# A change to a kernel

A Trainium2 kernel in raw Bass for eight cores. Each change is traced through the code before it is run; then its result is given, and at the end why.

## The inputs

From the reference program:

~~~python
kernel_name = 'mk_flamingo_gated_d2_seqx_r4_c56b54'
~~~

The reference program's inputs, by name, type and shape, before any split over the cores:

~~~text
x: float32 [16, 112, 256]
ctx_768: float32 [16, 375, 192]
mask_BxS2_bk0: bool [16, 375]
g_xattn: float32 [2]
g_ffn: float32 [2]
L0_xattn_ln_x_g: float32 [192]
L0_xattn_ln_x_b: float32 [192]
L0_xattn_ln_l_g: float32 [256]
L0_xattn_ln_l_b: float32 [256]
L0_xattn_qn_g: float32 [64]
L0_xattn_kn_g: float32 [64]
L0_xattn_Wq: float32 [256, 256]
L0_xattn_Wkv: float32 [512, 192]
L0_xattn_Wlkv: float32 [512, 256]
L0_xattn_Wo: float32 [256, 256]
L0_xattn_bo: float32 [256]
L0_ffn_gate_query: float32 [16, 256]
L0_ffn_log_temp: float32 []
L0_ffn_w1: float32 [16, 256, 1024]
L0_ffn_b1: float32 [16, 1024]
L0_ffn_w2: float32 [16, 1024, 256]
L0_ffn_b2: float32 [16, 256]
L1_xattn_Wq: float32 [256, 256]
L1_xattn_bq: float32 [256]
L1_xattn_Wk: float32 [192, 256]
L1_xattn_bk: float32 [256]
L1_xattn_Wv: float32 [192, 256]
L1_xattn_bv: float32 [256]
L1_xattn_Wo: float32 [256, 256]
L1_xattn_bo: float32 [256]
L1_ffn_attn_norm_w: float32 [256]
L1_ffn_ffn_norm_w: float32 [256]
L1_ffn_wq: float32 [256, 256]
L1_ffn_wk: float32 [256, 256]
L1_ffn_wv: float32 [256, 256]
L1_ffn_wo: float32 [256, 256]
L1_ffn_router_w: float32 [256, 8]
L1_ffn_w1: float32 [8, 256, 512]
L1_ffn_w3: float32 [8, 256, 512]
L1_ffn_w2: float32 [8, 512, 256]
L1_ffn_freqs_cis: float32 [512, 16]
~~~

## The kernel

This version passes the check below. Parts that the changes do not touch are left out, as marked.

~~~python
from contextlib import ExitStack
import concourse.bass as bass
from concourse import mybir
F32 = mybir.dt.float32
F16 = mybir.dt.float16
U8 = mybir.dt.uint8
ALU = mybir.AluOpType
ACT = mybir.ActivationFunctionType
AX = mybir.AxisListType
CORES = 8
B_ALL = 16
B = B_ALL // CORES
S, D = 112, 256
# ... lines 14 to 16 left out
DC = D // 128
# ... lines 18 to 20 left out
PAD = 32
HG = 128 // PAD
E0, F0, CAP = 16, 1024, 64
SINKHORN = 6
E1, F1, TOP = 8, 512, 2
W0 = D * F0 // 128
W1 = 2 * D
RING, PIECES, STAGES = 4, 2, 4
# ... lines 29 to 38 stand in the diff
NEG = -1e9
MASKED = 1e30
FAR = 2.0 ** 100
COLS, ROWS = {}, {}
for _name, _n in (("lnx_g", 2), ("lnx_b", 2), ("lnl_g", 2), ("lnl_b", 2),
# ... lines 44 to 57 left out
class Chain:
    def __init__(self, eng, sem, base=0):
        self.eng, self.sem, self.base, self.n = eng, sem, base, 0
    def __call__(self, instruction):
        self.n += 1
        instruction.then_inc(self.sem, 1)
        self.eng.wait_ge(self.sem, self.base + self.n)
class Core:
    def __init__(self, nc, inputs, out):
        self.nc, self.inp, self.out = nc, inputs, out
# ... lines 68 to 74 left out
        at = COLS[name][0] + c
        return self.cols[0:parts, at:at + n]
    def row(self, name, c=0, n=None, parts=S):
        at, width = ROWS[name]
        return self.rows[0:parts, at + c:at + c + (width - c if n is None else n)]
class Stage:
    def __init__(self, core, name):
        self.core, self.nc, self.name, self.stack = core, core.nc, name, ExitStack()
# ... lines 83 to 87 left out
    def sb(self, name, shape, dt=F32):
        return self.stack.enter_context(self.nc.sbuf_tensor(f"{self.name}_{name}", shape, dt))
    def bank(self, name, dt=F32, cols=512):
        return self.stack.enter_context(self.nc.psum_tensor(f"{self.name}_{name}", [128, cols], dt))
    def sem(self, name):
        self.core.spent.append(self.nc.alloc_semaphore(name=f"{self.name}_{name}"))
        return self.core.spent[-1]
def after(eng, sem, value):
    if not (isinstance(value, int) and value <= 0):
        eng.wait_ge(sem, value)
# ... lines 98 to 128 left out
def xa0_banks():
# ... lines 130 to 136 left out
    for n, event in enumerate(e for e in XA0_PE if e not in banks):
# ... lines 138 to 142 left out
def l0_xattn_stage(core):
    nc, inp = core.nc, core.inp
    def keep(name, shape, dt=F32):
        return core.stack.enter_context(nc.sbuf_tensor(name, shape, dt))
    core.stored = core.stack.enter_context(nc.semaphore("stored"))
    core.x = keep("x_tokens", [S, B, D])
    core.x_sums = keep("x_sums", [S, B, 6])
    core.ident = keep("ident", [128, 128])
    core.cols = keep("cols", [128, NCOLS])
    core.rows = keep("rows", [128, NROWS])
    core.half = keep("minus_half", [128, 64])
    core.identh = keep("ident_half", [128, 128], F16)
# ... lines 155 to 162 stand in the diff
    core.ctx = core.w0_stack.enter_context(nc.sbuf_tensor("ctx", [CP, B, CT, CD], F32))
    core.cT1 = core.w0_stack.enter_context(nc.sbuf_tensor("xa1_cT", [CF, B, 2, 2, C], F16))
    core.w1kv = core.w_staged[0:CF, STAGES - 1, 0:2 * W1].rearrange("p (c n) -> p c n", c=2)
    core.w1_hi, core.w1_lo = (core.w_first[0:CF, RING - 1, z, 0:2 * W1].rearrange("p (c n) -> p c n", c=2) for z in range(2))
    with Stage(core, "xa0") as st:
# ... lines 168 to 200 left out
        (x_in, rows_in, cols_in, ident_in, wkv_in, wl_in, wo_in, mask_in, gate_ready, half_ready, stats, var_ready,
# ... lines 202 to 205 left out
         hT_ready, wo_written, x_updated, gate_query_in, gates_in, gains_in) = (st.sem(n) for n in
# ... lines 207 to 213 left out
        core.first_in = [st.sem(f"first_in{n}") for n in range(STAGES)]
        core.second_in = [st.sem(f"second_in{n}") for n in range(RING)]
        core.high = {engine: st.sem(f"high_{engine}") for engine in ("act", "dve")}
        core.low = st.sem("low")
        core.w1_in, core.w1_hi_ready, core.w1_lo_ready, core.rT_written, core.rT_hi, core.rT_lo = (
            st.sem(n) for n in "w1_in w1_hi_ready w1_lo_ready rT_written rT_hi rT_lo".split())
        kT_ready = (kT_act, kT_dve)
        pT_ready = {"act": pT_act, "dve": pT_dve}
        at = xa0_at
# ... lines 223 to 239 left out
        with nc.Block() as block:
            @block.sync
            def _(sp):
# ... lines 243 to 246 left out
                sp.dma_start(core.ident[:], inp["ident"]).then_inc(ident_in, 16)
                sp.dma_start(wkv[:], inp["w0kv"].rearrange("(c p) n -> p c n", p=CF)).then_inc(wkv_in, 16)
                context(1)
                sp.dma_start(wl[:], inp["w0l"].rearrange("(c p) n -> p c n", p=128)).then_inc(wl_in, 16)
# ... lines 251 to 254 left out
                sp.dma_start(core.w1kv, inp["w1kv"].rearrange("(c p) n -> p c n", p=CF)).then_inc(core.w1_in, 16)
# ... lines 256 to 258 left out
                sp.dma_start(wo[:], inp["w0o"].rearrange("(c p) n -> p c n", p=128)).then_inc(wo_in, 16)
# ... lines 260 to 267 left out
            def _(pool):
# ... lines 269 to 281 left out
                pool.tensor_tensor(core.w1_lo, core.w1kv, core.w1_hi, ALU.subtract).then_inc(core.w1_lo_ready, 1)
# ... lines 283 to 285 left out
            def _(dve):
# ... lines 287 to 296 left out
                for what, b, j in XA0_DVE:
# ... lines 298 to 303 left out
                    if what == "cn":
                        dve.wait_ge(rstd_ready, 2 if b == 0 else 4)
                        for t in range(CT):
                            dve.tensor_scalar(cn[:, b, t, :], ctx[:, b, t, :], cmom[:, b, t, 0:1], crstd[:, b, t:t + 1],
                                              ALU.subtract, ALU.mult).then_inc(cn_ready, 1)
# ... lines 309 to 324 left out
                    if what == "xn":
# ... lines 326 to 330 left out
                        dve.tensor_scalar(xn[:, b, :], core.x[:, b, :], xmom[:, b, 0:1], xrstd[:, b:b + 1],
                                          ALU.subtract, ALU.mult).then_inc(xn_ready, 1)
# ... lines 333 to 415 left out
                    if what == "rT":
                        dve.wait_ge(core.rT_hi, at("rT", b, j))
                        dve.tensor_tensor(core.cT1[:, b, j, 1, :], bank_of("rT", b, j)[0:CF, 0:C], core.cT1[:, b, j, 0, :],
                                          ALU.subtract).then_inc(core.rT_lo, 1)
                    if what == "wo":
# ... lines 421 to 426 left out
                        dve.scalar_tensor_tensor(out=xn[:, b, :], in0=bank_of("wo", b, 0)[0:S, 0:D], scalar=core.gate[0:S, 0:1],
                                                 in1=bo[:], op0=ALU.mult, op1=ALU.add).then_inc(x_updated, 1)
                        dve.wait_ge(x_updated, 2 * at("wo", b) - 1)
                        dve.tensor_tensor(core.x[:, b, :], core.x[:, b, :], xn[:, b, :], ALU.add).then_inc(x_updated, 1)
                        dve.wait_ge(x_updated, 2 * at("wo", b))
                        dve.bn_stats(core.x_sums[:, b, :], core.x[:, b, :])
            @block.scalar
            def _(act):
                act.dma_start(core.x[:], inp["x"].rearrange("b s d -> s b d")).then_inc(x_in, 16)
                act.dma_start(core.rows[:, 0:4], inp["rows"][:, 0:4].broadcast_to([128, 4])).then_inc(gates_in, 16)
                act.dma_start(core.cols[:], inp["cols"]).then_inc(cols_in, 16)
# ... lines 438 to 442 left out
                for what, b, j in XA0_ACT:
                    if what == "split":
                        split_high(core, act, EARLY[j])
                    if what == "whigh":
                        act.wait_ge(core.w1_in, 16)
                        act.activation(core.w1_hi, core.w1kv, ACT.Copy).then_inc(core.w1_hi_ready, 1)
# ... lines 449 to 462 left out
                    if what == "kv":
                        act.wait_ge(kv_written, at("kv", b, j))
                        act.activation(kv[:, b, j, :], bank_of("kv", b, j)[0:CP, :], ACT.Copy).then_inc(kv_ready, 1)
# ... lines 466 to 618 left out
def load_second(core, sp, e, used=None):
# ... lines 620 to 623 left out
def wait_split(core, eng, e):
    eng.wait_ge(core.low, (e + 1) * PIECES)
def split_high(core, eng, j, used=None):
    e, p = divmod(j, PIECES)
    at = slice(p * W0 // PIECES, (p + 1) * W0 // PIECES)
# ... lines 629 to 634 left out
def split_low(core, eng, j):
    e, p = divmod(j, PIECES)
    at = slice(p * W0 // PIECES, (p + 1) * W0 // PIECES)
    eng.wait_ge(core.high[HIGH_BY[j]], HIGH_BY[:j + 1].count(HIGH_BY[j]))
    eng.tensor_tensor(core.w_first[:, e % RING, 1, at], core.w_staged[:, e % STAGES, at], core.w_first[:, e % RING, 0, at],
                      ALU.subtract).then_inc(core.low, 1)
# ... lines 641 to 652 left out
    def keep(name, shape, dt=F32):
        return core.xa1_stack.enter_context(core.nc.sbuf_tensor(name, shape, dt, side="right"))
    core.q1, core.q2 = (keep(n, [S, B, H1 // HG, HG * DIAGONAL], F16) for n in ("q1", "q2"))
    core.causal_heads, core.ident_scaled = (keep(n, [S, HG * S], F16) for n in ("causal_heads", "ident_scaled"))
class ContextPrep:
    def __init__(self, core, st, kept):
        nc = core.nc
        def keep(name, shape, dt=F32):
            return core.xa1_stack.enter_context(nc.sbuf_tensor(name, shape, dt, side="right"))
        self.core, self.inp = core, core.inp
        core.k1, core.k2 = (keep(n, [128, B, H1 // HG, C], F16) for n in ("k1", "k2"))
        core.v = keep("v", [CP, B, CT, H1, 2 * VW], F16)
        core.xa1_wq, core.xa1_wo = (keep(n, [128, DC, D]) for n in ("xa1_wq", "xa1_wo"))
        self.khi, self.klo = (kept(n, [128, B, DC, C], F16) for n in ("khi", "klo"))
        self.banks = [st.bank(f"front{n}") for n in range(FRONT_BANKS)]
        core.k_moved = st.sem("k_moved")
        (self.rest_in, self.k_written, self.k_hi, self.k_lo, self.k2_filled, self.v_written, self.v_hi, self.v_lo) = (
            st.sem(n) for n in "rest_in k_written k_hi k_lo k2_filled v_written v_hi v_lo".split())
# ... lines 671 to 674 left out
    def load(self, sp):
        for dst, src in ((self.core.xa1_wq, "w1q"), (self.core.xa1_wo, "w1o")):
            sp.dma_start(dst[:], self.inp[src].rearrange("(c p) n -> p c n", p=128)).then_inc(self.rest_in, 16)
    def terms(self):
        high, low = self.core.w1_hi, self.core.w1_lo
        return [(c, w, z) for c in range(2) for w, z in ((high, 0), (high, 1), (low, 0))]
    def place_keys(self, sp, i):
        first, second = slice(i * PAD, i * PAD + HD1), slice(i * PAD + HD1, (i + 1) * PAD)
# ... lines 683 to 686 left out
    def pe(self, pe, event, part=None):
# ... lines 688 to 692 left out
        bank, cT, terms = self.bank(event), self.core.cT1, self.terms()
# ... lines 694 to 716 left out
    def dve(self, dve, event):
        what, b, j = event
        n, bank = self.at(*event), self.bank(event)
        if what == "k":
            dve.wait_ge(self.k_hi, n)
            dve.scalar_tensor_tensor(out=self.klo[:, b, j, :], in0=bank[:, 0:C], scalar=self.core.col("bk", j),
                                     in1=self.khi[:, b, j, :], op0=ALU.add, op1=ALU.subtract).then_inc(self.k_lo, 1)
        if what == "v":
            dve.wait_ge(self.v_hi, n)
            dve.tensor_tensor(self.core.v[:, b, j, :, VW:VW + HD1], bank[0:CP, 0:D].rearrange("p (h d) -> p h d", d=HD1),
                              self.core.v[:, b, j, :, 0:HD1], ALU.subtract).then_inc(self.v_lo, 1)
def routing_stage(core, keep):
    nc, inp = core.nc, core.inp
    BE = B * E0
    core.norm_hi = keep("norm_hi", [S, B, D], F16)
    core.norm_lo = keep("norm_lo", [S, B, D], F16)
    core.place = keep("place", [S, BE])
    core.gates = keep("gates", [S, BE])
    core.b1 = keep("b1", [128, E0, F0 // 128])
    core.b2 = keep("b2", [128, E0, D])
    with Stage(core, "route") as st:
        core.biases_in = st.sem("biases_in")
# ... lines 739 to 761 left out
        (dve_step, normed, hi_ready, xT_written, xT_act, xT_dve, logits_written, d_ready, e_ready, s_ready, l_ready, t_ready,
         tT_written, um_ready, kernelT_ready, kernel_written, kernel_ready, u_ready, v_ready, vp_written, up_written,
         scaled_ready, affT_written, order_ready, place_written, tscale, var_ready, rstd_ready) = (
            st.sem(n) for n in "dve_step normed hi_ready xT_written xT_act xT_dve logits_written d_ready e_ready s_ready l_ready "
# ... lines 766 to 769 left out
        with nc.Block() as block:
            @block.sync
            def _(sp):
                prep.load(sp)
                sp.dma_start(core.b1[:].rearrange("p e f -> p (e f)"), inp["b1"]).then_inc(core.biases_in, 16)
# ... lines 775 to 788 left out
            def _(dve):
# ... lines 790 to 796 left out
                for b in range(B):
                    dve.tensor_scalar(xn[:, b, :], core.x[:, b, :], moments[:, b, 0:1], rstd[:, b:b + 1],
                                      ALU.subtract, ALU.mult).then_inc(normed, 1)
                dve.wait_ge(xT_written, B)
                dve.tensor_copy(xT[:, 1, :], xTb[1]).then_inc(xT_dve, 1)
                dve.tensor_copy(core.norm_hi[:], xn[:]).then_inc(hi_ready, 1)
                prep.dve(dve, ("k", 0, 0))
                dve.wait_ge(hi_ready, 1)
                dve.tensor_tensor(core.norm_lo[:], xn[:], core.norm_hi[:], ALU.subtract)
                dve.wait_ge(logits_written, 1)
                first = by_batch(logits[0:S, 0:BE])
                step(dve.tensor_reduce(m[:], first, AX.X, ALU.max))
                dve.tensor_tensor(by_batch(d[:]), first, widen(m[:], 2, E0), ALU.subtract).then_inc(d_ready, 1)
# ... lines 810 to 812 left out
                dve.scalar_tensor_tensor(out=by_batch(t[:]), in0=by_batch(d[:]), scalar=invt[:], in1=widen(ln[:], 2, E0),
                                         op0=ALU.mult, op1=ALU.subtract).then_inc(t_ready, 1)
# ... lines 815 to 852 left out
            def _(act):
# ... lines 854 to 856 left out
                act.activation(xT[:, 0, :], xTb[0], ACT.Copy).then_inc(xT_act, 1)
# ... lines 858 to 868 left out
                act.activation(kernel[:], kernelb, ACT.Copy).then_inc(kernel_ready, 1)
# ... lines 870 to 916 left out
def experts0_stage(core, keep):
    nc = core.nc
    FC = F0 // 128
# ... lines 920 to 923 left out
    with Stage(core, "ex0") as st:
# ... lines 925 to 931 left out
        y = st.sb("y", [SLOTS, 2, 2, D], F16)
# ... lines 933 to 935 left out
        yb = st.bank("yb")
        sc = [st.bank(f"sc{b}") for b in range(B)]
        pickTb = [bank[:].bitcast(F16) for bank in sc]
        (const, pick_ready, gat_written, xT_ready, gates_written, slot_gate_ready, pickT_written, pickT_ready,
         hid_written, h_ready, y_written, yf_ready, yhi_ready, ylo_ready, sc_written, x_updated, causal_in) = (st.sem(n) for n in
            "const pick_ready gat_written xT_ready gates_written slot_gate_ready pickT_written pickT_ready "
            "hid_written h_ready y_written yf_ready yhi_ready ylo_ready sc_written x_updated causal_in".split())
        three = ((0, 0), (0, 1), (1, 0))
        with nc.Block() as block:
            @block.sync
            def _(sp):
                for e in range(RING, E0):
                    if e - RING + LOADED_EARLY < E0:
                        load_first(core, sp, e - RING + LOADED_EARLY)
                    load_second(core, sp, e, y_written)
# ... lines 951 to 957 stand in the diff
            @block.gpsimd
            def _(pool):
                for j in range(EARLY.stop, E0 * PIECES):
                    split_low(core, pool, j)
                    if j in ARRAYS_AFTER:
# ... lines 963 to 969 left out
            def _(dve):
                place = core.place[:].rearrange("p (b e) -> p e b", e=E0)
                for first, last in ((0, 1), (1, E0)):
                    n = last - first
                    dve.tensor_tensor(pick[:, first:last, :, :],
                                      core.row("iota").unsqueeze(1).unsqueeze(1).broadcast_to([S, n, B, CAP]),
                                      widen(place[:, first:last, :], 3, CAP), ALU.is_equal).then_inc(pick_ready, 1)
# ... lines 977 to 979 left out
                dve.tensor_tensor(gates16[:, :, 1:2], gates, gates16[:, :, 0:1], ALU.subtract).then_inc(const, 1)
                def outputs(e):
                    dve.wait_ge(y_written, e + 1)
                    dve.tensor_tensor(yf[:, e % 2, :], yb[0:SLOTS, 0:D], core.b2[:, e, :], ALU.add).then_inc(yf_ready, 1)
# ... lines 984 to 1006 left out
                for b in range(B):
                    dve.wait_ge(sc_written, E0)
                    dve.tensor_tensor(core.x[:, b, :], core.x[:, b, :], sc[b][0:S, 0:D], ALU.add).then_inc(x_updated, 1)
                for b in range(B):
                    dve.wait_ge(x_updated, b + 1)
                    dve.bn_stats(core.x_sums[:, b, :], core.x[:, b, :])
            @block.scalar
            def _(act):
# ... lines 1015 to 1024 left out
                for i in range(E0 + 1):
                    if i < E0:
                        for f in range(FC):
                            act.wait_ge(hid_written, FC * i + HALF_F * (f // HALF_F + 1))
# ... lines 1029 to 1046 left out
            def _(pe):
# ... lines 1048 to 1057 left out
                def hidden(e):
# ... lines 1059 to 1061 left out
                    for f in range(FC):
# ... lines 1063 to 1066 left out
                        terms = [(c, a, z) for c in range(DC) for a, z in three]
# ... lines 1068 to 1071 left out
                def outputs(e):
                    pe.wait_ge(core.second_in[e % RING], 16 * (e // RING + 1))
                    pe.wait_ge(h_ready, FC * (e + 1))
# ... lines 1075 to 1080 left out
                    last.then_inc(y_written, 1)
# ... lines 1082 to 1092 left out
                for i in range(E0 + 2):
# ... lines 1094 to 1097 left out
                    if i == 0:
                        pe.wait_ge(const, 2)
                        pe.wait_ge(pick_ready, 2)
                        for e in range(E0):
                            for b in range(B):
                                last = pe.matmul(yb[b * CAP:(b + 1) * CAP, 2 * e:2 * e + 2], pick[:, e, b, :],
# ... lines 1104 to 1110 left out
                            last.then_inc(pickT_written, 1)
                    if 1 <= i <= E0:
                        outputs(i - 1)
                    if i >= 2:
# ... lines 1115 to 1138 stand in the diff
def attention_order():
    fill = {(0, 0): [("cq", 1, 0)], (2, 3): [("cnorm", 0, 0)], (4, 3): [("cnorm", 0, 1)],
            (5, 0): [("chT", 0, 0), ("chT", 0, 1)], (5, 1): [("cwo", 0, 0), ("cwo", 0, 1)], (5, 2): [("sln", 0, 0), ("turns", 0, 0)],
            (6, 1): [("sxr", 0, 0)], (6, 3): [("sx", 0, 0), ("cnorm", 1, 0)], (7, 1): [("sqk", 0, 0), ("sv", 0, 0)],
            (7, 3): [("sturn", 0, 0), ("chT", 1, 0)], (8, 2): [("shalf", 0, 0)],
            (8, 3): [("sq1T", 0, 0), ("skT", 0, 0), ("cnorm", 1, 1), ("chT", 1, 1), ("cwo", 1, 0), ("cwo", 1, 1)]}
# ... lines 1145 to 1147 left out
    order = [("cx", 0, 0), ("cx", 1, 0), ("cq", 0, 0), ("cq1T", 0, 0)] + of(0, "cmax", HG, 0) + of(0, "cmax", HG, 1)
    order += [("cq1T", 0, 1)] + of(0, "cmax", HG, 2) + of(0, "cmax", HG, 3) + of(1, "cmax", HG, 0) + [("cq2T", 0, 0)]
    order += of(1, "cmax", HG, 1) + [("cq1T", 0, 2)] + of(1, "cmax", HG, 2) + of(1, "cmax", HG, 3)
    for g in range(len(groups) + 1):
        order += of(g - 1, "clow", CT, 2) + of(g, "cst", CT, 0) + of(g + 2, "cmax", HG, 0) + of(g + 1, "cq2T")
        order += fill.get((g, 0), []) + of(g, "cst", CT, 1) + of(g, "chigh", CT, 0) + of(g + 2, "cmax", HG, 1)
        order += fill.get((g, 1), []) + of(g, "clow", CT, 0) + of(g, "cst", CT, 2) + of(g, "chigh", CT, 1)
        order += of(g - 1, "cpv", HG, 0) + of(g + 2, "cmax", HG, 2) + of(g, "clow", CT, 1) + of(g - 1, "cpv", HG, 1)
        order += fill.get((g, 2), []) + of(g, "chigh", CT, 2) + of(g + 2, "cmax", HG, 3) + of(g - 1, "cpv", HG, 2)
        order += of(g + 3, "cq1T") + of(g - 1, "cpv", HG, 3) + fill.get((g, 3), [])
    order += [("sln", 1, 0), ("smax", 0, 0), ("sq1T", 0, 1), ("sxr", 1, 0), ("skT", 0, 1), ("sx", 1, 0), ("smax", 0, 1),
              ("sq2T", 0, 0), ("sq1T", 0, 2), ("sqk", 1, 0), ("sst", 0, 0), ("smax", 0, 2), ("sq2T", 0, 1), ("sv", 1, 0),
              ("sturn", 1, 0), ("sst", 0, 1), ("sq2T", 0, 2), ("shalf", 1, 0), ("sq1T", 0, 3), ("smax", 0, 3), ("spv", 0, 0),
              ("sq1T", 1, 0), ("skT", 1, 0), ("sst", 0, 2), ("sq2T", 0, 3), ("smax", 1, 0), ("skT", 1, 1), ("spv", 0, 1),
              ("sq2T", 1, 0), ("sq1T", 1, 1), ("sst", 0, 3), ("smax", 1, 1), ("spv", 0, 2), ("sst", 1, 0), ("sq2T", 1, 1),
              ("sq1T", 1, 2), ("smax", 1, 2), ("spv", 0, 3), ("sst", 1, 1), ("sout", 0, 0), ("sq2T", 1, 2), ("sq1T", 1, 3),
              ("smax", 1, 3), ("shT", 0, 0), ("sst", 1, 2), ("spv", 1, 0), ("swo", 0, 0), ("swo", 0, 1), ("sq2T", 1, 3),
              ("sst", 1, 3), ("spv", 1, 1), ("shn", 0, 0), ("spv", 1, 2), ("srouter", 0, 0), ("spv", 1, 3), ("sout", 1, 0),
# ... lines 1166 to 1168 left out
ATTENTION_BANKS = {"cst": "score", "sx": "score", "skT": "score", "sst": "score", "cmax": "top", "sqk": "top", "smax": "top",
                   "cpv": "out", "spv": "out"}
ATTENTION_BANKS.update({what: "mix" for what in ("cx", "cq", "cq1T", "cq2T", "chT", "cwo", "sq1T", "sq2T", "sv", "shT", "swo",
                                                 "shn", "srouter")})
BANK_COUNT = {"score": 2, "top": 2, "out": 1, "mix": 3}
def bank_event(what, b, j):
    if what in ("cwo", "swo"):
        return what, b, 0
    if what == "cpv":
        return what, b, j - j % (H1 // 2)
    if what == "spv":
# ... lines 1180 to 1189 stand in the diff
    NC = H1 // HG
    W = HG * S
    wq, wo, k1, k2, v = core.xa1_wq, core.xa1_wo, core.k1, core.k2, core.v
    q1, q2, causal_heads, ident_scaled = core.q1, core.q2, core.causal_heads, core.ident_scaled
    core.base = keep("base", [S, B, D])
    core.hT = keep("hT", [128, 2, DC, B * S], F16)
    core.logits = keep("logits", [S, B, E1])
    with Stage(core, "at") as st:
        s_wqk, s_wv = st.sb("s_wqk", [128, DC, 2 * D]), st.sb("s_wv", [128, DC, D])
        s_wo, router = st.sb("s_wo", [128, DC, D]), st.sb("router", [128, DC, E1])
        freqs, cosr, sinr = (st.sb(n, [S, HD1]) for n in ("freqs", "cosr", "sinr"))
        kk, sv = st.sb("kk", [S, B, 2, H1 * PAD], F16), st.sb("sv", [S, B, H1, VW])
# ... lines 1202 to 1208 left out
        q1T, q2T = (st.sb(n, [128, 4, W], F16) for n in ("q1T", "q2T"))
# ... lines 1210 to 1223 left out
        (weights_in, freqs_in, zeroed, ones_made, sums_ready, stats, var_ready, rstd_ready, const, normed, xT_written, xT_ready,
         q_written, q_step, q_ready, q1T_written, q1T_ready, max_written, m_ready, q2T_written, q2T_ready, st_written,
         probs_ready, ph_ready, pl_dve, pl_pool, pv_written, norm_step, heads_ready, hT_written, hT_ready, wo_written,
         x_updated) = (st.sem(n) for n in
# ... lines 1228 to 1231 left out
        (s_stats, s_var, s_power, turns_ready, n_ready, xr_ready, sxT_written, sxT_ready, qk_written, rot_step, rot_ready, sq1_ready,
# ... lines 1233 to 1235 left out
         hn_written, hTf_ready, hi_ready, router_written, router_read) = (st.sem(n) for n in
# ... lines 1237 to 1241 left out
        def at(what, b, j=0):
# ... lines 1243 to 1260 left out
        def low(eng, b, j):
            c, t = divmod(j, CT)
            g = NC * b + c
            eng.wait_ge(ph_ready, CT * g + t + 1)
            after(eng, pv_written, HG * (g - 1))
            eng.tensor_tensor(pl[:, g % 2, t, :], pT[:, t, :], ph[:, g % 2, t, :], ALU.subtract)\
               .then_inc(lows_made(g, t)[0], 1)
        def low_by(b, j):
            return CLOW_BY[NC * b + j // CT, j % CT]
        with nc.Block() as block:
            @block.sync
            def _(sp):
# ... lines 1273 to 1279 stand in the diff
                pool.wait_ge(var_ready, 1)
                pool.tensor_tensor(rstd[:], ve[:], core.half[0:S, 0:B], ALU.pow).then_inc(rstd_ready, 1)
                pool.wait_ge(zeroed, 1)
                pool.wait_ge(q_ready, 1)
# ... lines 1284 to 1286 left out
                lows = iter(j for j in M_PIECES["at"] if M_LOW_BY[j] == "pool")
                for what, b, j in ATTENTION:
                    if what == "clow" and low_by(b, j) == "pool":
                        low(pool, b, j)
# ... lines 1291 to 1299 left out
            def _(dve):
# ... lines 1301 to 1308 left out
                for what, b, j in ATTENTION:
                    if what == "cx":
                        dve.wait_ge(rstd_ready, 1)
                        dve.tensor_scalar(xn[:, b, :], core.x[:, b, :], moments[:, b, 0:1], rstd[:, b:b + 1],
                                          ALU.subtract, ALU.mult).then_inc(normed, 1)
                    if what == "cq":
# ... lines 1315 to 1323 left out
                        dve.tensor_tensor(diagonal(q2, b)[:, :, 0:HD1], by_head(qf[:, b, :]), diagonal(q1, b)[:, :, 0:HD1],
                                          ALU.subtract).then_inc(q_ready, 1)
                    if what == "cq1T":
# ... lines 1327 to 1329 left out
                        dve.tensor_copy(q1T[:, n % 4, :], bank_of("cq1T", b, j)[:].bitcast(F16)[:, 0:W]).then_inc(q1T_ready, 1)
                    if what == "cq2T":
# ... lines 1332 to 1334 left out
                        dve.tensor_copy(q2T[:, n % 4, :], bank_of("cq2T", b, j)[:].bitcast(F16)[:, 0:W]).then_inc(q2T_ready, 1)
# ... lines 1336 to 1356 left out
                    if what == "cwo" and j == DC - 1:
                        n = at("cwo", b, j)
                        dve.wait_ge(wo_written, n)
                        dve.scalar_tensor_tensor(out=add[:, b, :], in0=bank_of("cwo", b)[0:S, 0:D], scalar=core.gate[0:S, 1:2],
                                                 in1=bo[:], op0=ALU.mult, op1=ALU.add).then_inc(x_updated, 1)
                        dve.wait_ge(x_updated, n - 1)
                        dve.tensor_tensor(core.x[:, b, :], core.x[:, b, :], add[:, b, :], ALU.add).then_inc(x_updated, 1)
                        dve.wait_ge(x_updated, n)
# ... lines 1365 to 1379 left out
                    if what == "sxr":
                        dve.wait_ge(s_power, b + 1)
                        dve.tensor_scalar(xn[:, b, :], core.x[:, b, :], smoments[:, b, 0:1], spower[:, b, 1:2],
                                          ALU.subtract, ALU.mult).then_inc(xr_ready, 1)
                        dve.tensor_scalar(core.base[:, b, :], core.x[:, b, :], smoments[:, b, 0:1], spower[:, b, 0:1],
                                          ALU.subtract, ALU.mult).then_inc(n_ready, 1)
# ... lines 1386 to 1399 left out
                    if what == "shalf":
                        n = at("shalf", b)
                        dve.wait_ge(khi_ready, n)
                        dve.tensor_tensor(k_places(b, 0)[:, :, HD1:PAD], qk[:, b, 1, :, :], k_places(b, 0)[:, :, 0:HD1],
                                          ALU.subtract).then_inc(sk1_ready, 1)
                        dve.wait_ge(sq1_ready, n)
                        dve.wait_ge(q2T_written, at("cq2T", b, NC - 1))
                        dve.tensor_tensor(diagonal(q2, b)[:, :, 0:HD1], qk[:, b, 0, :, :], diagonal(q1, b)[:, :, 0:HD1],
                                          ALU.subtract).then_inc(sq2_ready, 1)
                    if what == "sq1T":
# ... lines 1410 to 1413 left out
                        dve.tensor_copy(q1T[:, n % 4, :], bank_of("sq1T", b, j)[:].bitcast(F16)[:, 0:W]).then_inc(sq1T_ready, 1)
                    if what == "smax":
                        dve.wait_ge(smax_written, at("smax", b, j))
# ... lines 1417 to 1443 left out
                    if what == "srouter":
# ... lines 1445 to 1447 left out
                        dve.tensor_copy(hi, hTf[:, b, :, :]).then_inc(hi_ready, 1)
                        dve.wait_ge(hi_ready, n)
                        dve.tensor_tensor(lo, hTf[:, b, :, :], hi, ALU.subtract)
                        dve.wait_ge(router_written, n)
                        dve.tensor_copy(core.logits[:, b, :], bank_of("srouter", b)[0:S, 0:E1]).then_inc(router_read, 1)
# ... lines 1453 to 1455 left out
            def _(act):
                act.preload_act_table_set("natural_log_exp_and_others")
                highs = iter(M_PIECES["at"])
                for what, b, j in ATTENTION:
                    if what == "cx":
                        act.wait_ge(xT_written, at("cx", b))
# ... lines 1462 to 1467 left out
                    if what == "cst":
# ... lines 1469 to 1472 left out
                        act.activation(pT[:, t, :], bank_of("cst", b, j)[0:CP, 0:W], ACT.Exp).then_inc(probs_ready, 1)
                    if what == "chigh":
# ... lines 1475 to 1477 left out
                        act.activation(ph[:, g % 2, t, :], pT[:, t, :], ACT.Copy).then_inc(ph_ready, 1)
                    if what == "chT":
                        act.wait_ge(hT_written, at("chT", b, j))
                        act.activation(headsT[:, b, j, :], bank_of("chT", b, j)[:, 0:S], ACT.Copy).then_inc(hT_ready, 1)
# ... lines 1482 to 1486 left out
                    if what == "shalf":
# ... lines 1488 to 1490 left out
                        act.activation(k_places(b, 0)[:, :, 0:HD1], qk[:, b, 1, :, :], ACT.Copy).then_inc(khi_ready, 1)
                        act.activation(diagonal(q1, b).rearrange("p h (two d) -> p h two d", two=2),
                                       widen(qk[:, b, 0, :, :], 2, 2), ACT.Copy).then_inc(sq1_ready, 1)
                        act.activation(k_places(b, 1)[:, :, 0:HD1], qk[:, b, 1, :, :], ACT.Copy).then_inc(sk2_ready, 1)
                    if what == "sv":
                        act.wait_ge(v_written, at("sv", b))
                        act.activation(sv[:, b, :, 0:HD1], by_head(bank_of("sv", b)[0:S, 0:D]), ACT.Copy).then_inc(v_ready, 1)
                    if what == "skT":
                        act.wait_ge(kT_written, at("skT", b, j))
                        act.activation(kT[:, b, j, :, :].rearrange("p c s -> p (c s)"),
                                       bank_of("skT", b, j)[:].bitcast(F16)[:, 0:NC * S], ACT.Copy).then_inc(kT_ready, 1)
# ... lines 1502 to 1526 left out
            def _(pe):
# ... lines 1528 to 1533 left out
                def wait_read(what, b, j):
                    if what == "cpv":
                        pe.wait_ge(norm_step, 4 * at("cnorm", b, 2 * j // H1) - 1)
                    elif what == "spv":
                        pe.wait_ge(sheads_ready, at("sout", b))
                    elif what == "cwo":
                        pe.wait_ge(x_updated, at("cwo", b, DC - 1) - 1)
# ... lines 1541 to 1544 left out
                for what, b, j in ATTENTION:
# ... lines 1546 to 1550 left out
                    if what == "cx":
                        pe.wait_ge(normed, at("cx", b))
# ... lines 1553 to 1555 left out
                    if what == "cq":
                        pe.wait_ge(xT_ready, at("cx", b))
# ... lines 1558 to 1615 left out
                    if what in ("sq1T", "sq2T"):
                        pe.wait_ge(sq1_ready, at("shalf", b))
                        if what == "sq2T":
                            pe.wait_ge(sq2_ready, at("shalf", b))
                            pe.wait_ge(sm_ready, at("smax", b, j))
# ... lines 1621 to 1623 left out
                        last.then_inc((sq1T_written, sq2T_written)[what == "sq2T"], 1)
# ... lines 1625 to 1650 left out
                    if what == "shT":
                        pe.wait_ge(sheads_ready, at("sout", b))
# ... lines 1653 to 1664 left out
                    if what == "srouter":
                        pe.wait_ge(hTf_ready, DC * at("shn", b))
                        for c in range(DC):
                            last = pe.matmul(bank[0:S, 0:E1], hTf[:, b, c, :], router[:, c, :], start=(c == 0),
                                             stop=(c == DC - 1))
                        last.then_inc(router_written, 1)
def experts1_stage(core, keep):
    nc = core.nc
    FC = F1 // 128
    W = B * S
    place_mixture(core, keep, E1)
    with Stage(core, "ex1") as st:
        combine = st.sb("combine", [S, B, E1])
# ... lines 1678 to 1696 stand in the diff
                sp.wait_ge(core.stored, 16 * B)
            @block.vector
            def _(dve):
                step = Chain(dve, dve_step)
                def best(n):
                    step(dve.tensor_reduce(mx[:], l2[:], AX.X, ALU.max))
                    step(dve.tensor_tensor(eq[:], l2[:], widen(mx[:], 2, E1), ALU.is_equal))
# ... lines 1704 to 1713 left out
                def shares():
                    step(dve.tensor_tensor(combine[:], combine[:], sel[:], ALU.mult))
                    step(dve.tensor_reduce(tot[:], combine[:], AX.X, ALU.add))
                    step(dve.reciprocal(tot[:], tot[:]))
                    step(dve.tensor_scalar(tot[:], tot[:], core.gate[0:S, 3:4], None, ALU.mult))
                    step(dve.tensor_tensor(combine[:], combine[:], widen(tot[:], 2, E1), ALU.mult))
# ... lines 1720 to 1734 stand in the diff
                        after(dve, x_updated, B * (e - 1) + b + 1)
                        dve.scalar_tensor_tensor(out=core.x[:, b, :], in0=yb[(B * e + b) % 4][0:S, 0:D],
                                                 scalar=combine[:, b, e:e + 1], in1=core.x[:, b, :],
                                                 op0=ALU.mult, op1=ALU.add).then_inc(x_updated, 1)
                step(dve.tensor_reduce(mx[:], core.logits[:], AX.X, ALU.max))
                dve.tensor_tensor(l2[:], core.logits[:], widen(mx[:], 2, E1), ALU.subtract).then_inc(diff_ready, 1)
                step(dve.memset(sel[:], 0.0))
                step(dve.memset(ones[:], 1.0))
                dve.wait_ge(diff_ready, 1)
# ... lines 1744 to 1757 stand in the diff
                        update(e - 1)
                update(E1 - 1)
            @block.scalar
            def _(act):
                def silu(i):
# ... lines 1763 to 1790 stand in the diff
                        for m, banks, ready, written in ((0, ub, g_ready, u_written), (1, zb, p_ready, z_written)):
                            after(pe, ready, i - 1)
                            for q, (c, a, z) in enumerate(terms):
                                last = pe.matmul(banks[i % 2][:, 0:W],
                                                 core.m_split[e][:, a, m, c * F1 + f * 128:c * F1 + (f + 1) * 128],
# ... lines 1796 to 1810 stand in the diff
                        hidden(e)
                    if e >= 1:
                        outputs(e - 1)
def build(nc, inputs, out):
    core = Core(nc, inputs, out)
    with core.stack:
# ... lines 1817 to 1819 left out
                def keep(name, shape, dt=F32):
                    return kept.enter_context(nc.sbuf_tensor(name, shape, dt))
                routing_stage(core, keep)
                place_diagonals(core)
                experts0_stage(core, keep)
        core.clear_semaphores()
        with ExitStack() as kept:
            def keep(name, shape, dt=F32):
# ... lines 1828 to 1835 stand in the diff
            core.clear_semaphores()
            experts1_stage(core, keep)
            core.clear_semaphores()
def kernel(**inputs):
# ... lines 1840 to 1876 left out
    for core in range(CORES):
# ... lines 1878 to 1902 left out
~~~

## The check

Each version is built for the chip and then run in the instruction-level simulator with its race detector on. The run must end, and the outputs must be finite and agree with the reference within bounds. A version can fail by a data race, a semaphore race, a deadlock, NaN or inf, wrong values, a read of memory that it has not written, or a refusal by the build. The simulator fills memory that was never written with NaN and refuses most reads of bytes that still belong to an earlier tile.

## Change 1, to the kernel above

~~~diff
--- before.py
+++ after.py
@@ -29,10 +29,10 @@
 HIGH_BY = ["dve" if e >= 1 and p == 1 else "act" for e in range(E0) for p in range(PIECES)]
 EARLY = range(0, PIECES)
 LOADED_EARLY = STAGES + EARLY.stop // PIECES
-M_STAGED = 2
-M_LOADS = {"ex0": (0, M_STAGED), "at": (M_STAGED, 5), "ex1": (5, E1)}
-M_PIECES = {"at": range(0, 3 * 4), "ex1": range(3 * 4, 3 * E1)}
-M_LOW_BY = ["pool" if j < 6 else "dve" for j in range(3 * E1)]
+M_STAGED = 4
+M_KEPT = 4
+M_PIECES = {"at": range(0, 2 * M_KEPT), "ex1": range(2 * M_KEPT, 2 * E1)}
+M_LOW_BY = ["pool" if j < 6 else "dve" for j in range(2 * E1)]
 LN_EPS = 1e-5
 RMS_EPS = 1e-6
 RMS_MIN_SQ = 1e-16
@@ -155,8 +155,7 @@
     core.gate_query = keep("gate_query", [128, DC, E0])
     core.gate = keep("gate_tanh", [128, 4])
     core.w_staged = keep("w_staged", [128, STAGES, W0])
-    core.m_staged = core.w_staged[:, 0:STAGES - 1, :].rearrange("p s w -> p (s w)")\
-        .rearrange("p (e n f) -> p e n f", e=M_STAGED, n=3)
+    core.m_staged = core.w_staged[:].rearrange("p e (n f) -> p e n f", n=2)
     core.m_in = [core.stack.enter_context(nc.semaphore(f"m_in{n}")) for n in range(M_STAGED)]
     core.w_first = core.w0_stack.enter_context(nc.sbuf_tensor("w0_first", [128, RING, 2, W0], F16))
     core.w_second = core.w0_stack.enter_context(nc.sbuf_tensor("w0_second", [128, RING, W0], F32))
@@ -951,7 +950,7 @@
                     if e - RING < HG:
                         core.prep.place_keys(sp, e - RING)
                 sp.dma_start(causal[:], core.inp["causal"]).then_inc(causal_in, 16)
-                for e in range(*M_LOADS["ex0"]):
+                for e in range(M_STAGED):
                     wait_split(core, sp, E0 - STAGES + e + 1)
                     load_mixture(core, sp, e, e + 1)
                 sp.wait_ge(core.k_moved, 16 * HG * 2 * 3)
@@ -1115,24 +1114,29 @@
                         scatter(i - 2)
 def place_mixture(core, keep, last):
     for e in range(len(core.m_split), last):
-        core.m_split.append(keep(f"m_split{e}", [128, 2, 3, 2 * F1], F16))
+        core.m_split.append(keep(f"m_split{e}", [128, 2, 2, 2 * F1], F16))
+        core.m_last.append(keep(f"m_last{e}", [128, 2 * F1]))
 def load_mixture(core, sp, first, last):
     for e in range(first, last):
         if e >= M_STAGED:
-            wait_low(core, sp, 3 * (e - M_STAGED + 1))
-        for n, name in enumerate(("m_w1", "m_w3", "m_w2")):
-            sp.dma_start(core.m_staged[:, e % M_STAGED, n, :].rearrange("p (c f) -> p c f", f=F1 if name != "m_w2" else D),
+            wait_low(core, sp, 2 * (e - M_STAGED + 1))
+        for n, name in enumerate(("m_w1", "m_w3")):
+            sp.dma_start(core.m_staged[:, e % M_STAGED, n, :].rearrange("p (c f) -> p c f", f=F1),
                          core.inp[name][e, :, :].rearrange("(c p) f -> p c f", p=128))\
               .then_inc(core.m_in[e % M_STAGED], 16)
+def load_last(core, sp, first, last):
+    for e in range(first, last):
+        sp.dma_start(core.m_last[e][:].rearrange("p (c f) -> p c f", f=D),
+                     core.inp["m_w2"][e, :, :].rearrange("(c p) f -> p c f", p=128)).then_inc(core.m_last_in, 16)
 def mixture_high(core, eng, j):
-    e, n = divmod(j, 3)
-    eng.wait_ge(core.m_in[e % M_STAGED], 48 * (e // M_STAGED + 1))
+    e, n = divmod(j, 2)
+    eng.wait_ge(core.m_in[e % M_STAGED], 32 * (e // M_STAGED + 1))
     eng.activation(core.m_split[e][:, 0, n, :], core.m_staged[:, e % M_STAGED, n, :], ACT.Copy).then_inc(core.m_high, 1)
 def wait_low(core, eng, n):
     for by in ("pool", "dve"):
         after(eng, core.m_low[by], M_LOW_BY[:n].count(by))
 def mixture_low(core, eng, j):
-    e, n = divmod(j, 3)
+    e, n = divmod(j, 2)
     eng.wait_ge(core.m_high, j + 1)
     eng.tensor_tensor(core.m_split[e][:, 1, n, :], core.m_staged[:, e % M_STAGED, n, :], core.m_split[e][:, 0, n, :],
                       ALU.subtract).then_inc(core.m_low[M_LOW_BY[j]], 1)
@@ -1180,10 +1184,9 @@
         return what, b, 0
     return what, b, j
 BANK_ORDER = {n: [e for e in ATTENTION if ATTENTION_BANKS.get(e[0]) == n and bank_event(*e) == e] for n in BANK_COUNT}
-M_HIGHS_AFTER = {("cx", 1, 0): 5, ("chigh", 0, 5): 1, ("chigh", 0, 11): 1, ("sq2T", 0, 1): 1, ("sq2T", 0, 3): 1,
-                 ("sq2T", 1, 0): 1, ("sq2T", 1, 2): 1, ("sst", 1, 3): 1}
+M_HIGHS_AFTER = {("cx", 1, 0): 4, ("chigh", 0, 5): 1, ("chigh", 0, 11): 1, ("sq2T", 0, 1): 1, ("sq2T", 1, 1): 1}
 M_LOWS_AFTER = {"pool": {("cq1T", 0, 0): 4, ("clow", 0, 4): 1, ("clow", 0, 10): 1},
-                "dve": {("sq1T", 0, 3): 2, ("smax", 1, 3): 2, ("sout", 1, 0): 2}}
+                "dve": {("sq1T", 0, 3): 1, ("smax", 1, 3): 1}}
 CLOW_BY = {(g, t): "dve" if t == CT - 1 and g in (1, 3, 7) else "pool" for g in range(B * H1 // HG) for t in range(CT)}
 def l1_attention_stage(core, keep):
     nc, inp = core.nc, core.inp
@@ -1273,7 +1276,8 @@
                 sp.dma_start(freqs[:], inp["freqs"][0:S, :]).then_inc(freqs_in, 16)
                 for dst, src in ((s_wqk, "s_wqk"), (s_wv, "s_wv"), (s_wo, "s_wo"), (router, "router")):
                     sp.dma_start(dst[:], inp[src].rearrange("(c p) n -> p c n", p=128)).then_inc(weights_in, 16)
-                load_mixture(core, sp, *M_LOADS["at"])
+                load_last(core, sp, 0, M_KEPT)
+                load_mixture(core, sp, M_STAGED, E1)
                 sp.wait_ge(weights_in, 16 * 4)
             @block.gpsimd
             def _(pool):
@@ -1678,19 +1682,18 @@
         l2, eq, run, sel, ones = (st.sb(n, [S, B, E1]) for n in ("l2", "eq", "run", "sel", "ones"))
         mx, tot = st.sb("mx", [S, B]), st.sb("tot", [S, B])
         g = st.sb("g", [128, 2, W])
-        p = st.sb("p", [128, 2, W])
-        split = st.sb("split", [128, 2, 2, FC, W], F16)
+        p = st.sb("p", [128, 2, FC, W])
         ub = [st.bank("u0"), st.bank("u1")]
         zb = [st.bank("z0"), st.bank("z1")]
         yb = [st.bank(f"y{n}") for n in range(4)]
-        (u_written, z_written, g_ready, p_ready, hi_ready, lo_ready, y_written, x_updated, dve_step,
+        (u_written, z_written, g_ready, p_ready, y_written, x_updated, dve_step,
          exp_ready, diff_ready) = (st.sem(n) for n in
-            "u_written z_written g_ready p_ready hi_ready lo_ready y_written x_updated dve_step "
+            "u_written z_written g_ready p_ready y_written x_updated dve_step "
             "exp_ready diff_ready".split())
         with nc.Block() as block:
             @block.sync
             def _(sp):
-                load_mixture(core, sp, *M_LOADS["ex1"])
+                load_last(core, sp, M_KEPT, E1)
                 for b in range(B):
                     sp.wait_ge(x_updated, B * (E1 - 1) + b + 1)
                     sp.dma_start(core.out[b, :, :], core.x[:, b, :]).then_inc(core.stored, 16)
@@ -1720,15 +1723,11 @@
                     step(dve.scalar_tensor_tensor(out=core.x[:], in0=core.base[:], scalar=core.gate[0:S, 3:4],
                                                   in1=core.x[:], op0=ALU.mult, op1=ALU.add))
                 def product(i):
+                    e, f = divmod(i, FC)
                     dve.wait_ge(z_written, i + 1)
                     dve.wait_ge(g_ready, i + 1)
-                    after(dve, lo_ready, i - 1)
-                    dve.tensor_tensor(p[:, i % 2, :], zb[i % 2][:, 0:W], g[:, i % 2, :], ALU.mult).then_inc(p_ready, 1)
-                def low(i):
-                    e, f = divmod(i, FC)
-                    dve.wait_ge(hi_ready, i + 1)
-                    dve.tensor_tensor(split[:, e % 2, 1, f, :], p[:, i % 2, :], split[:, e % 2, 0, f, :], ALU.subtract)\
-                       .then_inc(lo_ready, 1)
+                    after(dve, y_written, B * (e - 1))
+                    dve.tensor_tensor(p[:, e % 2, f, :], zb[i % 2][:, 0:W], g[:, i % 2, :], ALU.mult).then_inc(p_ready, 1)
                 def update(e):
                     for b in range(B):
                         dve.wait_ge(y_written, B * e + b + 1)
@@ -1744,14 +1743,10 @@
                 for e in range(E1):
                     for i in range(FC * e, FC * (e + 1)):
                         product(i)
-                        if i >= 1:
-                            low(i - 1)
                         if e == 0 and i % FC < TOP:
                             best(i % FC)
                     if e == 0:
                         shares()
-                    if e == E1 - 1:
-                        low(FC * E1 - 1)
                     if e >= 1:
                         for j in M_PIECES["ex1"][2 * (e - 1):2 * e]:
                             mixture_low(core, dve, j)
@@ -1763,28 +1758,20 @@
                     act.wait_ge(u_written, i + 1)
                     after(act, p_ready, i - 1)
                     act.activation(g[:, i % 2, :], ub[i % 2][:, 0:W], ACT.Silu).then_inc(g_ready, 1)
-                def high(i):
-                    e, f = divmod(i, FC)
-                    act.wait_ge(p_ready, i + 1)
-                    after(act, y_written, B * (e - 1))
-                    act.activation(split[:, e % 2, 0, f, :], p[:, i % 2, :], ACT.Copy).then_inc(hi_ready, 1)
                 act.wait_ge(diff_ready, 1)
                 act.activation(combine[:], l2[:], ACT.Exp).then_inc(exp_ready, 1)
                 highs = iter(M_PIECES["ex1"])
                 for i in range(FC * E1):
                     silu(i)
-                    if i >= 1:
-                        high(i - 1)
                     if i % 2:
                         for j in highs:
                             mixture_high(core, act, j)
                             break
-                high(FC * E1 - 1)
             @block.tensor
             def _(pe):
                 three = ((0, 0), (0, 1), (1, 0))
                 def hidden(e):
-                    wait_low(core, pe, 3 * e + 2)
+                    wait_low(core, pe, 2 * e + 2)
                     for f in range(FC):
                         i = FC * e + f
                         terms = [(c, a, z) for c in range(DC) for a, z in three]
@@ -1796,15 +1783,13 @@
                                                  core.hT[:, z, c, :], start=(q == 0), stop=(q == len(terms) - 1))
                             last.then_inc(written, 1)
                 def outputs(e):
-                    wait_low(core, pe, 3 * e + 3)
-                    pe.wait_ge(lo_ready, FC * (e + 1))
-                    terms = [(f, a, z) for f in range(FC) for a, z in three]
+                    pe.wait_ge(core.m_last_in, 16 * (M_KEPT if e < M_KEPT else E1))
+                    pe.wait_ge(p_ready, FC * (e + 1))
                     for b in range(B):
                         after(pe, x_updated, B * (e - 2) + b + 1)
-                        for q, (f, a, z) in enumerate(terms):
-                            last = pe.matmul(yb[(B * e + b) % 4][0:S, 0:D], split[:, e % 2, a, f, b * S:(b + 1) * S],
-                                             core.m_split[e][:, z, 2, f * D:(f + 1) * D], start=(q == 0),
-                                             stop=(q == len(terms) - 1))
+                        for f in range(FC):
+                            last = pe.matmul(yb[(B * e + b) % 4][0:S, 0:D], p[:, e % 2, f, b * S:(b + 1) * S],
+                                             core.m_last[e][:, f * D:(f + 1) * D], start=(f == 0), stop=(f == FC - 1))
                         last.then_inc(y_written, 1)
                 for e in range(E1 + 1):
                     if e < E1:
@@ -1828,8 +1813,8 @@
                 return kept.enter_context(nc.sbuf_tensor(name, shape, dt))
             def signal(name):
                 return kept.enter_context(nc.semaphore(name))
-            core.m_split = []
-            place_mixture(core, keep, M_PIECES["at"].stop // 3)
+            core.m_split, core.m_last, core.m_last_in = [], [], signal("m_last_in")
+            place_mixture(core, keep, M_KEPT)
             core.m_high, core.m_low = signal("m_high"), {by: signal(f"m_low_{by}") for by in ("pool", "dve")}
             with core.xa1_stack:
                 l1_attention_stage(core, keep)
~~~

### Trace

1. The diff, in order.
 - Constants: M_STAGED 2 to 4, new M_KEPT = 4. M_LOADS is gone. There are two pieces per expert, so M_PIECES "at" is 0..7 and "ex1" is 8..15.
 - `core.m_staged`: now all four stages of `w_staged`, viewed as [128, 4, 2, 1024]. `m_in` grows to four semaphores.
 - ex0 sync: the loop `range(*M_LOADS["ex0"])` (0, 1) becomes `range(M_STAGED)` (0..3). Its wait line is kept.
 - `place_mixture`, `load_mixture`, `load_last`, `mixture_high`, `mixture_low`: m_split loses its third array, m_last is new in fp32, and counts change from 3 to 2 and from 48 to 32.
 - M_HIGHS_AFTER and M_LOWS_AFTER: the schedules shrink.
 - Attention sync: `load_last(0, 4)`, then `load_mixture(4, 8)`.
 - ex1: `p` becomes [128, 2, FC, W]; `split`, hi_ready and lo_ready go; the output matmuls become fp32.
 - `experts1` sync: `load_last(4, 8)`. build: `m_last_in` is new.

2. View of `m_staged`. W0 = 256 * 1024 / 128 = 2048, so `"p e (n f) -> p e n f", n=2` gives f = 1024 = 2*F1. Expert e now sits exactly in stage e. Formerly one expert took 3 * 1024 = 3072 columns: expert 0 covered stage 0 and half of stage 1, and expert 1 covered the rest of stage 1 and stage 2. Shapes agree: m_w1 and m_w3 have c = 2 and f = 512, which fills 1024.

3. Is a stage free when ex0 overwrites it? The loop is
 `for e in range(M_STAGED):` / `wait_split(core, sp, E0 - STAGES + e + 1)` / `load_mixture(core, sp, e, e + 1)`.
 `wait_split` is `eng.wait_ge(core.low, (e + 1) * PIECES)`, with E0 = 16, STAGES = 4, PIECES = 2.
 - e = 0: argument 13, low >= 28. Stage 0 last held expert 12, whose pieces are j = 24, 25, so 26 would suffice. Safe.
 - e = 1: argument 14, low >= 30. Safe.
 - e = 2: argument 15, low >= 32. Safe for expert 14 in stage 2.
 - e = 3: argument 16, low >= 34.
 The old loop ended at e = 1, asking for 30; its +1 came from the stage straddle of step 2.

4. Can `core.low` reach 34? The printed incrementer is `split_low`, with `.then_inc(core.low, 1)`, once per piece j. Piece j indexes `HIGH_BY[j]`, a list of E0 * PIECES = 32 entries, and `e, p = divmod(j, PIECES)` for 16 experts gives j = 0..31. In ex0 the pool runs `for j in range(EARLY.stop, E0 * PIECES)`, that is j = 2..31, 30 increments. The early pieces j = 0, 1 add two more. The total is 32. A later piece would be expert 16, which does not exist, and `HIGH_BY[32]` would be out of range.
 The early calls stand in left-out lines, but the meaning of `wait_split`, low >= (e + 1) * 2 for expert e, fits exactly one increment per piece. The value 34 is therefore never reached.

5. What does the sync queue do then? The wait is emitted in the sync queue before the load of e = 3. Instructions after it, `sp.wait_ge(core.k_moved, 16 * HG * 2 * 3)` among them, are never reached. The block cannot end while sync is parked. Other engines can finish their ex0 work, but nothing they do increments `low` past 32, and `core.clear_semaphores()` comes after the stage. This is an unsatisfiable wait, on every schedule, which is the first cause of a hang that the Trainium skill's page on debugging hangs names.

6. Could an earlier failure pre-empt this, such as the build running out of space? Per expert, the old m_split was 2*3*1024*2 = 12288 bytes; the new one is 2*2*1024*2 = 8192 plus m_last 1024*4 = 4096, again 12288. M_KEPT = 4 equals the old 12 // 3 = 4. In ex1, p and split took 1792 + 7168 bytes, and the new p takes 2*4*224*4 = 7168. Space does not grow.

7. Are the new operands legal? `p` and `m_last` are both fp32 SBUF operands of `pe.matmul`, as are `hTf` and `router` in srouter. The output is [112, 256] fp32, 1 KiB, within one bank. The subscript `p[:, e % 2, f, b * S:(b + 1) * S]` has 112 columns. The vector write to `p` takes one PSUM input and one SBUF input. Legal.

8. Does stage 3 conflict with `w1kv`, which sits at `w_staged[0:CF, STAGES - 1, ...]`? It is read by whigh and by the pool subtraction in xa0. Stage 3 already carried experts such as 15 later on, and mixture expert 3 would follow those. Closed, and in any case not reached before the hang.

9. Attention piece counts. Highs: 4+1+1+1+1 = 8. Lows: pool 4+1+1 = 6, matching `j < 6`, and dve 1+1 = 2. `load_mixture` for e = 4..7 waits for 2, 4, 6, 8 lows and m_in reaches 64 on its second use, matching `32 * (e // M_STAGED + 1)`. Consistent.

10. ex1 loops. dve lows: e = 1 gives pieces 8, 9 and e = 4 gives 14, 15. hidden(4) wants 10 lows, and these follow in the dve order. Highs go on odd i = 1..15. `product(i)` writes p slot e % 2 after y_written >= 2*(e-1), which means outputs(e-2) is complete; at e = 0 and 1 the wait is skipped. The removed hi_ready and lo_ready waits leave no dangling user: outputs waits p_ready >= 4*(e+1), and silu's `after(act, p_ready, i - 1)` still guards g.

11. `m_last_in`. The attention stage issues four loads without a printed wait for them there, and ex1 issues four more while `outputs(0)` waits for 64. Could ex1 completions fill that count? If some attention loads were still in flight, yes: the skill's DMA page warns that two DMAs sharing a semaphore can do so. On the printed lines this is a possible semaphore race, but it lies two stages after ex0.

12. Ranking. The certain and earliest fault is the sync wait for low >= 34 in ex0 when only 32 increments exist. The `m_last_in` sharing is possible only, and later. No printed line makes the build refuse for space or operands. The forecast is that experts0 stops with sync waiting for ever.

Verdict before the run: it deadlocks (chance of passing: 3 in 100).

### Result

The version deadlocked.

~~~text
DeadlockException: Deadlock detected!
simulate(): machine quiescent with 5 timeline(s) still parked — deadlock:
  Core 0: SP is stuck at I-1174 (DMACopy, kernel.py:1124): xa0_low (Sem174) is 32 and must be >= 34. Everything found on this core that adds to it has run; PL I-1242 (TensorTensor, kernel.py:638) is the last in program order.
  Core 0: PL is stuck at I-3191 (EventSemaphore, just before kernel.py:71): barrier_Pool_Activation_PE_DVE_SP_gather (Sem96) is 3 and must be >= 4. SP I-3188 (Drain, just after kernel.py:1124) would add 1, but comes 3 instructions after I-1174, where SP is stuck; 20 more instructions would add to it.
  Core 0: DVE is stuck at I-3187 (EventSemaphore, just after kernel.py:1011): barrier_Pool_Activation_PE_DVE_SP_release (Sem97) is 0 and must be >= 1. PL I-3192 (EventSemaphore, just before kernel.py:71) would add 4, but comes 1 instruction after I-3191, where PL is stuck; 5 more instructions would add to it.
  Core 0: PE is stuck at I-3185 (EventSemaphore, just after kernel.py:1088): barrier_Pool_Activation_PE_DVE_SP_release (Sem97) is 0 and must be >= 1. PL I-3192 (EventSemaphore, just before kernel.py:71) would add 4, but comes 1 instruction after I-3191, where PL is stuck; 5 more instructions would add to it.
  Core 0: ACT is stuck at I-3183 (EventSemaphore, just after kernel.py:1043): barrier_Pool_Activation_PE_DVE_SP_release (Sem97) is 0 and must be >= 1. PL I-3192 (EventSemaphore, just before kernel.py:71) would add 4, but comes 1 instruction after I-3191, where PL is stuck; 5 more instructions would add to it.
~~~

## Trying a fix

Steps 3 to 5 found this: SP waits for xa0_low at 34, while PL has run its last addition at 32. The `+ 1` in `wait_split` must go, giving 26, 28, 30, 32. Step 11's shared `m_last_in` also gets a wait for its first 64 before more loads.

~~~diff
--- before.py
+++ after.py
@@ -952,5 +952,5 @@
                 sp.dma_start(causal[:], core.inp["causal"]).then_inc(causal_in, 16)
                 for e in range(M_STAGED):
-                    wait_split(core, sp, E0 - STAGES + e + 1)
+                    wait_split(core, sp, E0 - STAGES + e)
                     load_mixture(core, sp, e, e + 1)
                 sp.wait_ge(core.k_moved, 16 * HG * 2 * 3)
@@ -1694,4 +1694,5 @@
             @block.sync
             def _(sp):
+                sp.wait_ge(core.m_last_in, 16 * M_KEPT)
                 load_last(core, sp, M_KEPT, E1)
                 for b in range(B):
~~~

Mixture expert e now waits exactly for the lows of expert 12 + e, the last holder of its stage, and 32 is reachable. In ex1 the four new increments come after the 64 that `outputs(0)` counts, and the attention loads supply that 64 without waiting for ex1. Neither edit takes space. The remaining risk is a fault in left-out lines that the deadlock hid, such as another user of stage 3; the printed counts agree, so a pass is likely. Chance of passing: 88 in 100.

The patched version failed with a data race.

~~~text
RaceCondition: Single-core race (core 0)
READ(w_staged) without proper synchronization with prior op WRITE(w_staged) which is DVE instruction #358, but this READ is only synchronized with DVE instructions through #356.
Prior Instruction I-3553 : DVE TensorTensor wait:S[at_turns_ready]>=3 out=[dt.float32@w_staged_set+6656:[[8192, 112], [1, 512]]] in=[dt.float32@at_top1_set:[[512, 112], [1, 512]], dt.float32@at_cosr_set:[[16, 112], [0, 32], [1, 16]]] op=AluOpType.mult  update:S[at_rot_step]++1
Current Instruction I-3824 : ACT Activation wait:S[m_in3]>=32 out=[dt.float16@m_split3_set:[[4096, 128], [1, 1024]]] in=[dt.float32@w_staged_set+6144:[[8192, 128], [1, 1024]], 0, 1, 0] func=ActivationFunctionType.Copy  update:S[m_high]++1
~~~

### A second try, on top of the first

The first fault is gone: no wait is stuck any more. The deadlock hid this race, which the first forecast had named as a risk. ACT's high split of mixture expert 3 reads `w_staged` from column 6144, waiting only for `m_in3` at 32. DVE's attention multiplication writes 512 columns from 6656. Stage 3 covers 6144 to 8191, so a left-out line likely keeps attention scratch there, and an order alone would leave expert 3 overwritten. The enlarged `m_staged` with `M_STAGED = 4` set it off; the old view ended at 6143. A repair must leave stage 3 alone, so three stages stay exact, one expert each. Expert 7 then waits for 2 * (7 - 3 + 1) = 10 lows, but attention makes 8, so its load must move to ex1.

~~~diff
--- before.py
+++ after.py
@@ -30,5 +30,5 @@
 EARLY = range(0, PIECES)
 LOADED_EARLY = STAGES + EARLY.stop // PIECES
-M_STAGED = 4
+M_STAGED = 3
 M_KEPT = 4
 M_PIECES = {"at": range(0, 2 * M_KEPT), "ex1": range(2 * M_KEPT, 2 * E1)}
@@ -156,5 +156,5 @@
     core.gate = keep("gate_tanh", [128, 4])
     core.w_staged = keep("w_staged", [128, STAGES, W0])
-    core.m_staged = core.w_staged[:].rearrange("p e (n f) -> p e n f", n=2)
+    core.m_staged = core.w_staged[:, 0:M_STAGED, :].rearrange("p e (n f) -> p e n f", n=2)
     core.m_in = [core.stack.enter_context(nc.semaphore(f"m_in{n}")) for n in range(M_STAGED)]
     core.w_first = core.w0_stack.enter_context(nc.sbuf_tensor("w0_first", [128, RING, 2, W0], F16))
@@ -1278,5 +1278,5 @@
                     sp.dma_start(dst[:], inp[src].rearrange("(c p) n -> p c n", p=128)).then_inc(weights_in, 16)
                 load_last(core, sp, 0, M_KEPT)
-                load_mixture(core, sp, M_STAGED, E1)
+                load_mixture(core, sp, M_STAGED, M_STAGED + M_KEPT)
                 sp.wait_ge(weights_in, 16 * 4)
             @block.gpsimd
@@ -1696,4 +1696,5 @@
                 sp.wait_ge(core.m_last_in, 16 * M_KEPT)
                 load_last(core, sp, M_KEPT, E1)
+                load_mixture(core, sp, M_STAGED + M_KEPT, E1)
                 for b in range(B):
                     sp.wait_ge(x_updated, B * (E1 - 1) + b + 1)
~~~

Mixture staging again ends at column 6143. Attention loads experts 3 to 6 behind 2, 4, 6 and 8 lows, all made there. In ex1 expert 7 waits for DVE's lows 8 and 9, made at e = 1, before ACT needs its pieces after i = 13 and 15. Its semaphore `m_in[1]` reaches 96, as `mixture_high` asks. No space is added. A further fault in left-out lines is possible but less likely. Chance of passing: 89 in 100.

The patched version passed the check.

The passing run confirms three exact stages with expert 7 loaded in ex1; no chip run was made. The patch cures both faults, giving up the fourth stage and expert 7's load during attention. "must go" is too strong: three trips make the `+ 1` reachable. So is "must leave stage 3 alone", resting on a left-out scratch line: splitting expert 3 before the first scratch write, and loading expert 7 after the last scratch use, would keep the users apart too, if those left-out lines allow it. That order was not run. The `m_last_in` wait was never tested alone.

## Why change 1 failed

A wait must ask for no more than its semaphore can receive. The rule comes from the code and the message. Two experts of 3072 columns over stages of 2048 protected the first kernel: its last wait was 30. By arithmetic three stages alone ask for 32 at most; dropping the `+ 1` gives 26, 28, 30, enough because mixture expert e lies wholly in the stage of expert 12 + e. Neither was run alone. A chip would hang on the first fault too: the skill's page on debugging hangs lists unsatisfiable semaphore waits as a cause.

The second fault has its own rule: data staged in a buffer must be read before another user writes there, or be loaded after that use, with that order enforced, as by a wait. `m_in` counts the loads and says nothing of the vector engine's write. The view of `STAGES - 1` stages protected these lines before the change.

The trace in hindsight. The forecast was right for the version as changed. Steps 3 and 4 decided it, and both hold. Step 4 rested on left-out lines for the two early pieces; the count in the first message settles that. Step 5's account of the other engines finishing ex0 is borne out by their barrier waits.

Step 8 checked `w1kv` as the other user of stage 3 and wrongly closed the question. The run of the first try showed a further user, a vector write in the attention stage, which the deadlock had hidden.

Step 11's doubt is not settled. The first run stopped in ex0, and both tries add a wait for 64 on `m_last_in` before the ex1 loads. The patched version passed with that wait, so its run does not show whether the shared semaphore would have raced without it.

To carry over. When a loop that waits on a finished producer's count is lengthened, or its buffer layout realigned, recompute the last trip's wait value against the total number of increments, and recheck any `+ 1` that served the old layout. When a view grows over more of a buffer, look for every other user of the added part in each later stage through which the data must survive.
